# A change to a kernel

A Trainium2 kernel in raw Bass. Each change is traced through the code before it is run; then its result is given, and at the end why.

## The inputs

From the reference program:

~~~python
kernel_name = 'mk_decoder_postln_d1_seqx_r4_19af16'
~~~

The reference program's inputs, by name, type and shape:

~~~text
x: float32 [32, 128, 256]
ctx_2048: float32 [32, 128, 512]
mask_BxS2_fk1: float32 [32, 128]
L0_attn_Wq: float32 [256, 256]
L0_attn_Wk: float32 [256, 256]
L0_attn_Wv: float32 [256, 256]
L0_attn_conv_q: float32 [256, 4]
L0_attn_conv_k: float32 [256, 4]
L0_attn_conv_v: float32 [256, 4]
L0_attn_Wb: float32 [256, 4]
L0_attn_fir_s: float32 [256, 3]
L0_attn_fir_m: float32 [256, 15]
L0_attn_fir_l: float32 [256, 64]
L0_attn_gW1: float32 [5376, 512]
L0_attn_gb1: float32 [512]
L0_attn_gW2: float32 [512, 20]
L0_attn_gb2: float32 [20]
L0_attn_log_tau: float32 [4]
L0_attn_eps_logit: float32 [4, 5]
L0_attn_norm_w: float32 [64]
L0_attn_Wo: float32 [256, 256]
L0_xattn_W_src: float32 [512, 512]
L0_xattn_b_src: float32 [512]
L0_xattn_W_tgt: float32 [256, 256]
L0_xattn_b_tgt: float32 [256]
L0_xattn_W_out: float32 [256, 512]
L0_xattn_b_out: float32 [256]
L0_ffn_w_router: float32 [8, 256]
L0_ffn_wg: float32 [8, 256, 352]
L0_ffn_wu: float32 [8, 256, 352]
L0_ffn_wd: float32 [8, 352, 256]
L0_ffn_wg_s: float32 [256, 352]
L0_ffn_wu_s: float32 [256, 352]
L0_ffn_wd_s: float32 [352, 256]
~~~

## The kernel

This version passes the check below. Parts that the changes do not touch are left out, as marked.

~~~python
import math
import concourse.bass as bass
from concourse import mybir
from contextlib import ExitStack, contextmanager
B, L, D = 32, 128, 256
H, DV = 4, 64
NP = 5
TAPS = 4
FIRS = (3, 15, 64)
CTX = 512
XH, XD = 8, 32
GH = 512
NE, EH = 8, 352
KD = D // 128
BLK = 512
BB = BLK // L
NBLK = B * L // BLK
CB = 32
NC = L // CB
# ... lines 20 to 24 left out
HT = -(-EH // 128)
HR = [min(128, EH - 128 * t) for t in range(HT)]
# ... lines 27 to 32 left out
HK = DV // FC
# ... lines 34 to 60 left out
def staged_pair_loop(eng, count, *stages):
    most = max(lag for _, lag in stages)
    fill = most + most % 2 + 2
    def turn(n):
        for step, lag in stages:
            if 0 <= n - lag < count:
                step((n - lag) // 2, (n - lag) % 2)
    for n in range(fill):
        turn(n)
    with eng.Fori(fill // 2, count // 2) as j:
        for u in range(2):
            for step, lag in stages:
                step(j + (u - lag) // 2, (u - lag) % 2)
    for n in range(count, count + most):
        turn(n)
def overlapped_pairs(eng, count, *steps):
    pairs = count // 2
    first = min(lag for _, _, lag in steps)
    last = max(lag for _, _, lag in steps)
    def turn(j):
        for step, u, lag in steps:
            if 0 <= j - lag < pairs:
# ... lines 83 to 85 left out
    with eng.Fori(last + 1, pairs + first) as j:
        for step, u, lag in steps:
            step(j - lag, u)
    for j in range(pairs + first, pairs + last):
# ... lines 90 to 92 left out
def is_early(j, u, count):
    return isinstance(j, int) and 2 * j + u < count
# ... lines 95 to 97 left out
    def signal(name):
        taken.append(nc.alloc_semaphore(name))
        return taken[-1]
# ... lines 101 to 117 left out
def build_constants(nc, M):
    with signals(nc) as signal, ExitStack() as ctx:
# ... lines 120 to 129 left out
        def _(sp):
# ... lines 131 to 133 left out
            sp.dma_start(norm_w[0:DV, :], M.norm_w_dram).then_inc(loaded, 16)
            sp.dma_start(norm_w[DV:128, :], M.norm_w_dram).then_inc(loaded, 16)
# ... lines 136 to 180 left out
def project(nc, M):
# ... lines 182 to 184 left out
    with signals(nc) as signal, ExitStack() as ctx:
        def sb(name, shape):
            return ctx.enter_context(nc.sbuf_tensor(name, shape, fp32))
# ... lines 188 to 201 left out
        GPART = DV // NBLK
        gsum = sb("gate_rows", [80, GPART, GH])
        gpart = sb("gate_part", [80, 2, GPART, GH])
        psum = ctx.enter_context(nc.psum_tensor("proj_psum", [128, 8, BLK], fp32))
# ... lines 206 to 233 left out
        def _(sp):
# ... lines 235 to 239 left out
            def load_x(j, u):
# ... lines 241 to 247 left out
            pair_loop(sp, NBLK, load_x)
        @block.tensor
        def _(pe):
# ... lines 251 to 259 left out
            def derived(j, u):
# ... lines 261 to 264 left out
                for q in range(BB):
                    tok = slice(q * L, q * L + L)
# ... lines 267 to 274 left out
                for g in range(BB // 2):
                    pe.wait_ge(v_kept, 2 * n + g)
                    for q in (2 * g, 2 * g + 1):
                        for t in range(KD):
                            at = (q % 2) * D + t * 128
                            mm = pe.transpose(psum[:, V_BANK, at:at + 128],
# ... lines 281 to 283 left out
                    for q in (2 * g, 2 * g + 1):
                        for h in range(H):
                            rows = slice((h % 2) * DV, (h % 2) * DV + DV)
                            at = (2 * (q % 2) + h // 2) * L
                            kT = qkv[rows, u, KD + h // 2, q * L:q * L + L]
                            mm = pe.matmul(psum[:, G_BANK + h % 2, at:at + L], kT, kT, start=True, stop=True)
# ... lines 290 to 294 left out
        def _(act):
# ... lines 296 to 329 left out
            def store_qk(j, u):
                act.wait_ge(silu_done, NT * (2 * j + u) + 2 * KD)
                for i, dst in enumerate((M.qT_dram, M.kT_dram)):
                    act.dma_start(dst[:, bass.ds((2 * j + u) * BLK, BLK)].rearrange("(k p) n -> p k n", p=128),
                                  qkv[:, u, KD * i:KD * i + KD, :]).then_inc(qk_stored[u], 16)
            def store_decays(j, u):
                n = 2 * j + u
                act.wait_ge(nd_done, BB * (n + 1))
                for c in range(NC):
                    rows = slice(c * CB, c * CB + CB)
                    act.dma_start(M.nd_dram[bass.ds(BB * n, BB), :, rows, :].rearrange("b h t c -> t (b h) c"),
                                  ndG[rows, u, :, :, rows].rearrange("t b h c -> t (b h) c")).then_inc(nd_stored[u], 16)
                act.dma_start(M.ndg_dram[bass.ds(BB * n, BB)].rearrange("b t n -> t b n"),
                              ndG[:, u, :, :, :].rearrange("t b h c -> t b (h c)")).then_inc(nd_stored[u], 16)
            staged_pair_loop(act, NBLK, (convolved, 0), (store_qk, 0), (small, 1), (store_decays, 2))
            for u in range(2):
                act.wait_ge(qk_stored[u], 32 * (NBLK // 2))
                act.wait_ge(nd_stored[u], 16 * (NC + 1) * (NBLK // 2))
        @block.vector
        def _(dve):
            dve.memset(headsel[:, :], 0.0).then_inc(taps_step, 1)
            dve.wait_ge(taps_step, 1)
            dve.memset(headsel[0:DV, 0:1], 1.0)
            dve.memset(headsel[DV:128, 1:2], 1.0).then_inc(sel_set, 1)
# ... lines 354 to 372 left out
            def decays(j, u):
# ... lines 374 to 395 left out
                dve.wait_ge(nd_stored[u], 16 * (NC + 1) * j)
# ... lines 397 to 437 left out
def invert_and_filter(nc, M):
    NFIR = len(FIRS)
    with signals(nc) as signal, ExitStack() as ctx:
        def sb(name, shape):
            return ctx.enter_context(nc.sbuf_tensor(name, shape, fp32))
        def sem(name):
            return signal(name)
        nd = sb("neg_decay_blocks", [128, NC, CB, CB])
        inv = sb("inverses", [128, NC, CB, CB])
        prod = sb("products", [128, 2, 2, (CB - 1) * (CB - 1)])
        toep = sb("toep", [REACH, 2, NFIR, QUART, TC])
        window = sb("window", [REACH, 2, NQ, B, FC])
        psum = ctx.enter_context(nc.psum_tensor("fir_psum", [128, 2, FC, NQ * B], fp32))
# ... lines 451 to 457 left out
        blank = sem("window_blank")
# ... lines 459 to 464 left out
        def _(sp):
            sp.dma_start(nd[:, :, :, :], M.nd_dram.rearrange("b h (c i) j -> (b h) c i j", i=CB)).then_inc(nd_in, 16)
            sp.wait_ge(blank, 2)
# ... lines 468 to 494 left out
            for g in range(2):
                sp.wait_ge(inv_row[g], CB - 1)
            sp.dma_start(M.inv_dram.rearrange("b h (c i) j -> (b h) c i j", i=CB), inv[:, :, :, :]).then_inc(inv_stored, 16)
            sp.wait_ge(inv_stored, 16)
        @block.gpsimd
        def _(pool):
            pool.memset(toep[:, :, :, :, :], 0.0).then_inc(blank, 1)
            pool.memset(window[:, :, :, :, :], 0.0).then_inc(blank, 1)
# ... lines 503 to 527 left out
        def _(dve):
            dve.memset(inv[:, :, :, :], 0.0).then_inc(inv_set, 1)
            dve.wait_ge(inv_set, 1)
            for c in range(NC):
                ins = dve.memset(inv[:, c, :, :].rearrange("p k i -> p (k i)")[:, 0:CB * CB:CB + 1], 1.0)
            ins.then_inc(inv_set, 1)
            dve.wait_ge(inv_set, 2)
            dve.wait_ge(nd_in, 16)
            for i in range(1, CB):
                for g in range(2):
                    blocks = slice(2 * g, 2 * g + 2)
                    if i > 1:
                        dve.wait_ge(inv_row[g], i - 1)
                    p = prod[:, g, :, 0:i * i].rearrange("p c (k j) -> p c k j", j=i)
                    dve.tensor_tensor(p, inv[:, blocks, 0:i, 0:i], wide(nd[:, blocks, i, 0:i], [128, 2, i, i], 2),
                                      ALU.mult).then_inc(inv_mul[g], 1)
                for g in range(2):
                    blocks = slice(2 * g, 2 * g + 2)
                    dve.wait_ge(inv_mul[g], i)
                    p = prod[:, g, :, 0:i * i].rearrange("p c (k j) -> p c k j", j=i)
                    dve.tensor_reduce(inv[:, blocks, 0:i, i], p, AX.X, ALU.add).then_inc(inv_row[g], 1)
def mix_paths(nc, M):
    P, W, PW = 2, DV * H, 2 * DV * H
    PAIRS = B // P
    with signals(nc) as signal, ExitStack() as ctx:
        def sb(name, shape):
            return ctx.enter_context(nc.sbuf_tensor(name, shape, fp32))
        qT = sb("qT_tiles", [128, KD, P * L])
        kT = sb("kT_tiles", [128, KD, P * L])
        xT = sb("xT_tiles", [128, KD, P * L])
# ... lines 558 to 564 stand in the diff
        sq = sb("path_squares", [128, P, NP, D])
        stat = sb("path_stats", [128, 2, P, NP * H, 4])
        statT = sb("path_statsT", [80, P * L])
        hid = sb("gate_hiddenT", [128, GH // 128, P * L])
        lg = sb("gate_logits", [128, P, H, NP])
        ex = sb("gate_exps", [128, P, NP, H])
        hsum = sb("gate_sums", [128, 4, P, H])
        mean_sq = sb("mixed_mean_squares", [128, 2, P * H])
        mix_r = sb("mixed_inverse_norms", [128, P * H])
        own = sb("own_weighted_value", [128, P, D])
        mixed = sb("mixed", [128, P, D])
        mixT = sb("mixedT", [128, KD, P * L])
        y = sb("residual", [128, P, D])
        bn = sb("ln_stats", [128, P, 6])
        mv = sb("ln_mean_var", [128, P, 2])
        ln_r = sb("ln_inverse_std", [128, P])
        ln_s = sb("ln_shift", [128, P])
        gw1x = sb("gate_w1_x", [128, KD, GH])
        carrier = sb("carrier", [128, 1])
        psum = ctx.enter_context(nc.psum_tensor("mix_psum", [128, 8, 512], fp32))
        EVEN, ODD, CROSS, SOLVE, GATE, TAIL = 0, 1, 2, 4, 5, 7
# ... lines 586 to 592 stand in the diff
        cross_mm = signal("cross_mm")
        rows_mm = signal("solution_rows_mm")
        solved_mm = signal("delta_mm")
        masked = signal("scores_masked")
        cross_kept = signal("cross_kept")
        row_kept = signal("solution_rows_kept")
        rhs_made = signal("rhs_made")
        delta_kept = signal("delta_kept")
        delta_squared = signal("delta_squared")
        paths_squared = signal("paths_squared")
        ssq_made = signal("squares_summed")
        norms_made = signal("norms_made")
        statsT_mm = signal("statsT_mm")
        statT_kept = signal("statT_kept")
        hidden_x_mm = signal("hidden_x_mm")
        hidden_mm = signal("hidden_mm")
        gelu_done = signal("gelu_done")
        logits_mm = signal("logits_mm")
        logits_step = signal("logits_step")
        shifted = signal("logits_shifted")
        exps_done = signal("exps_done")
        probs_step = signal("probs_step")
        probs_done = signal("probs_done")
        own_weighted = signal("own_paths_weighted")
        weighted = signal("paths_weighted")
        mix_step = signal("mix_step")
        mix_summed = signal("mix_summed")
        mix_squared = signal("mix_squared")
        norm_step = signal("mix_norm_step")
        mean_made = signal("mix_mean_squares_made")
        mix_power = signal("mix_power_done")
        mix_scaled = signal("mix_scaled")
        mixT_mm = signal("mixT_mm")
        mixT_kept = signal("mixT_kept")
        output_mm = signal("output_mm")
        ln_step = signal("ln_step")
        residual_kept = signal("residual_kept")
        var_made = signal("ln_var_made")
        ln_power = signal("ln_power_done")
        shift_made = signal("ln_shift_made")
        x1_done = signal("x1_done")
        block = ctx.enter_context(nc.Block())
        def pairs(j, u):
            return bass.ds(P * (2 * j + u), P)
        def tile(j, u, t):
            return P * (2 * j + u) + t
        @block.sync
# ... lines 640 to 657 stand in the diff
                sp.dma_start(xT[:, :, :], M.xT_dram[:, cols].rearrange("(k p) n -> p k n", p=128)).then_inc(gate_in, 16)
            def load_x(j, u):
# ... lines 660 to 670 stand in the diff
                        rows = slice((h % 2) * DV, (h % 2) * DV + DV)
                        at = (2 * t + h // 2) * L
                        cols = slice(t * L, t * L + L)
                        mm = pe.matmul(psum[:, EVEN + h % 2, at:at + L], kT[rows, h // 2, cols], qT[rows, h // 2, cols],
                                       start=True, stop=True)
# ... lines 676 to 681 stand in the diff
                for t in range(P):
                    for h in range(H):
                        at = h * (L - CB)
                        mm = pe.matmul(psum[0:L - CB, CROSS + t, at:at + L - CB], nd[:, t, h, 0:L - CB],
                                       inv[:, t, h, CB:L], start=True, stop=True)
                mm.then_inc(cross_mm, 1)
            def solve_rows(c):
                rows = slice(c * CB, c * CB + CB)
# ... lines 690 to 696 stand in the diff
                    pe.wait_ge(row_kept, NC * i + c)
# ... lines 698 to 704 stand in the diff
            def delta_rows(j, u):
                i = 2 * j + u
                pe.wait_ge(row_kept, NC * (i + 1))
                pe.wait_ge(masked, i + 1)
                for t in range(P):
                    for h in range(H):
                        at = t * W + h * DV
                        mm = pe.matmul(psum[:, DELTA, at:at + DV], att[:, t, h, :], xs[:, u, at:at + DV], start=True, stop=True)
                mm.then_inc(solved_mm, 1)
            def statsT(j, u):
                i = 2 * j + u
                pe.wait_ge(norms_made, i + 1)
                for t in range(P):
                    mm = pe.transpose(psum[0:80, STATT, t * L:t * L + L], stat[:, u, t, :, :].rearrange("p a s -> p (a s)"),
                                      M.ident[:, :])
                mm.then_inc(statsT_mm, 1)
            def hidden_x(m):
                def step(j, u):
                    i = 2 * j + u
                    if m == 0:
                        pe.wait_ge(gate_in, 16 * (i + 1))
                    if m == 0 and not is_early(j, u, 1):
                        pe.wait_ge(gelu_done, 2 * i - 1)
                    if m == 2:
                        pe.wait_ge(gelu_done, 2 * i)
                    at = (m % 2) * P * L
                    for k in range(KD):
                        mm = pe.matmul(psum[:, GATE + m // 2, at:at + P * L], gw1x[:, k, m * 128:m * 128 + 128], xT[:, k, :],
                                       start=(m % 2 == 0 and k == 0), stop=False)
                    mm.then_inc(hidden_x_mm, 1)
                return step
            def hidden_stats(g):
                def step(j, u):
                    i = 2 * j + u
                    if g == 0:
                        pe.wait_ge(statT_kept, i + 1)
                    for m in (2 * g, 2 * g + 1):
                        at = (m % 2) * P * L
                        mm = pe.matmul(psum[:, GATE + g, at:at + P * L], M.gw1s[:, m * 128:m * 128 + 128], statT[:, :],
                                       start=False, stop=(m % 2 == 1))
                    mm.then_inc(hidden_mm, 1)
                return step
            def logits(j, u):
                i = 2 * j + u
                pe.wait_ge(gelu_done, 2 * (i + 1))
                for t in range(P):
                    for m in range(GH // 128):
                        mm = pe.matmul(psum[:, LOGITS, t * H * NP:t * H * NP + H * NP], hid[:, m, t * L:t * L + L],
                                       M.gw2[:, m, :], start=(m == 0), stop=(m == GH // 128 - 1))
                mm.then_inc(logits_mm, 1)
            def mixedT(j, u):
                i = 2 * j + u
                pe.wait_ge(mix_scaled, i + 1)
                pe.wait_ge(residual_kept, i)
                for t in range(P):
                    for k in range(KD):
                        at = k * P * L + t * L
                        mm = pe.transpose(psum[:, TAIL, at:at + L], mixed[:, t, k * 128:k * 128 + 128], M.ident[:, :])
                mm.then_inc(mixT_mm, 1)
            def output(j, u):
                i = 2 * j + u
                pe.wait_ge(mixT_kept, i + 1)
                for t in range(P):
                    for k in range(KD):
                        mm = pe.matmul(psum[:, TAIL, t * D:t * D + D], mixT[:, k, t * L:t * L + L], M.wo[:, k, :],
# ... lines 770 to 779 stand in the diff
                i = 2 * j + u
                act.wait_ge(delta_kept, i + 1)
                act.activation(sq[:, :, 3, :], delta[:, u, :, :], ACT.Square).then_inc(delta_squared, 1)
# ... lines 783 to 792 stand in the diff
            def keep_rows(c):
                rows = slice(c * CB, c * CB + CB)
                def step(j, u):
                    i = 2 * j + u
                    act.wait_ge(rows_mm, NC * i + c + 1)
                    act.activation(xs[rows, u, :], psum[rows, SOLVE, :], ACT.Copy).then_inc(row_kept, 1)
                return step
            def square_paths(j, u):
                i = 2 * j + u
                act.wait_ge(ssq_made, i)
                for t in range(P):
                    act.activation(sq[:, t, 0:3, :].rearrange("p f (k c) -> p (f k) c", c=FC),
                                   filtered_tile(M, tile(j, u, t)), ACT.Square)
                act.activation(sq[:, :, 4, :].rearrange("p b (k c) -> p b k c", c=FC),
                               M.value[:, :, pairs(j, u), :].rearrange("p k b c -> p b k c"), ACT.Square).then_inc(paths_squared, 1)
            def norms(j, u):
                i = 2 * j + u
                act.wait_ge(ssq_made, i + 1)
                act.activation(stat[:, u, :, :, 3], stat[:, u, :, :, 1], ACT.Sqrt).then_inc(norms_made, 1)
            def copy_stats(j, u):
                i = 2 * j + u
                act.wait_ge(statsT_mm, i + 1)
                act.wait_ge(hidden_mm, 2 * i)
                act.activation(statT[:, :], psum[0:80, STATT, 0:P * L], ACT.Copy).then_inc(statT_kept, 1)
            def gelu(g):
                def step(j, u):
                    i = 2 * j + u
                    act.wait_ge(hidden_mm, 2 * i + g + 1)
                    act.wait_ge(logits_mm, i)
                    for m in (2 * g, 2 * g + 1):
                        at = (m % 2) * P * L
                        a = act.activation(hid[:, m, :], psum[:, GATE + g, at:at + P * L], ACT.Gelu, bias=M.gb1[:, m:m + 1])
                    a.then_inc(gelu_done, 1)
                return step
            def exps(j, u):
                i = 2 * j + u
                act.wait_ge(shifted, i + 1)
                act.wait_ge(weighted, i)
                act.activation(ex[:, :, :, :].rearrange("p b f h -> p b h f"), lg[:, :, :, :], ACT.Exp).then_inc(exps_done, 1)
            def square_mix(j, u):
                i = 2 * j + u
                act.wait_ge(mix_summed, i + 1)
                act.wait_ge(x1_done, i)
                act.activation(y[:, :, :], mixed[:, :, :], ACT.Square).then_inc(mix_squared, 1)
            def copy_mixed(j, u):
                i = 2 * j + u
                act.wait_ge(mixT_mm, i + 1)
                act.wait_ge(output_mm, i)
                act.activation(mixT[:, :, :].rearrange("p k t -> p (k t)"), psum[:, TAIL, :], ACT.Copy).then_inc(mixT_kept, 1)
            def normalize(j, u):
                i = 2 * j + u
                act.wait_ge(shift_made, i + 1)
                for t in range(P):
                    a = act.activation(value_tile(M, tile(j, u, t)), chunks(y[:, t, :]), ACT.Identity, scale=ln_r[:, t:t + 1],
# ... lines 847 to 855 stand in the diff
                return ap.rearrange("p (h d) -> p h d", d=DV)
            def mask_scores(j, u):
                i = 2 * j + u
                dve.wait_ge(scores_mm, i + 1)
                dve.wait_ge(solved_mm, i)
                dve.tensor_tensor(att[:, :, :, :].rearrange("p u (a b) t -> p b (u a) t", b=2),
                                  psum[:, EVEN:ODD + 1, :].rearrange("p b (a t) -> p b a t", t=L),
                                  wide(wide(M.causal[:, :], [128, 2 * P, L], 1), [128, 2, 2 * P, L], 1),
                                  ALU.mult).then_inc(masked, 1)
            def scale_delta(j, u):
                i = 2 * j + u
                dve.wait_ge(solved_mm, i + 1)
                if not is_early(j, u, 2):
                    dve.wait_ge(mix_summed, i - 1)
                dve.tensor_tensor(heads(delta[:, u, :, :].rearrange("p b w -> p (b w)")), heads(psum[:, DELTA, :]),
                                  wide(M.rq[:, pairs(j, u), :].rearrange("p b h -> p (b h)"), [128, P * H, DV], 2),
                                  ALU.mult).then_inc(delta_kept, 1)
            def path_sums(t):
                def step(j, u):
                    i = 2 * j + u
                    if not is_early(j, u, 2):
                        dve.wait_ge(statsT_mm, i - 1)
                    fir, val = filtered_heads(M, tile(j, u, t)), value_heads(M, tile(j, u, t))
                    for s, mag in ((0, False), (2, True)):
                        dve.tensor_reduce(stat[:, u, t, 0:12, s], fir, AX.XY, ALU.add, apply_absolute_value=mag)
                        dve.tensor_reduce(stat[:, u, t, 16:20, s], val, AX.XY, ALU.add, apply_absolute_value=mag)
                return step
            def delta_sums(j, u):
                i = 2 * j + u
                dve.wait_ge(delta_kept, i + 1)
                for s, mag in ((0, False), (2, True)):
                    dve.tensor_reduce(stat[:, u, :, 12:16, s], delta[:, u, :, :].rearrange("p b (h d) -> p b h d", d=DV),
                                      AX.X, ALU.add, apply_absolute_value=mag)
            def square_sums(j, u):
# ... lines 890 to 892 left out
                dve.tensor_reduce(stat[:, u, :, :, 1], sq[:, :, :, :].rearrange("p b f (h d) -> p b (f h) d", d=DV),
                                  AX.X, ALU.add).then_inc(ssq_made, 1)
            def shift_logits(j, u):
# ... lines 896 to 909 left out
            def probabilities(j, u):
# ... lines 911 to 925 left out
            def sum_paths(j, u):
# ... lines 927 to 936 left out
            def mix_norm(j, u):
# ... lines 938 to 942 left out
                dve.tensor_scalar(mean_sq[:, 1, :], mean_sq[:, 0, :], 1.0 / DV, 1e-5, ALU.mult, ALU.add).then_inc(mean_made, 1)
            def scale_mix(j, u):
                i = 2 * j + u
                dve.wait_ge(mix_power, i + 1)
                own = heads(mixed[:, :, :].rearrange("p b w -> p (b w)"))
                dve.tensor_tensor(own, own, wide(mix_r[:, :], [128, P * H, DV], 2), ALU.mult).then_inc(mix_scaled, 1)
            def residual(j, u):
                i = 2 * j + u
                dve.wait_ge(output_mm, i + 1)
                dve.wait_ge(x_in, 16 * (i + 1))
                dve.tensor_tensor(y[:, :, :].rearrange("p b w -> p (b w)"), psum[:, TAIL, :],
                                  x[:, :, :].rearrange("p b w -> p (b w)"), ALU.add).then_inc(residual_kept, 1)
                dve.wait_ge(residual_kept, i + 1)
                for t in range(P):
                    ins = dve.bn_stats(bn[:, t, :], y[:, t, :])
                ins.then_inc(ln_step, 1)
                dve.wait_ge(ln_step, 2 * i + 1)
                dve.memset(carrier[:, :], 0.0)
                for t in range(P):
                    ins = dve.bn_aggr(mv[:, t, :], bn[:, t, :])
                ins.then_inc(ln_step, 1)
                dve.wait_ge(ln_step, 2 * i + 2)
                dve.tensor_scalar(mv[:, :, 1], mv[:, :, 1], 1e-5, None, ALU.add).then_inc(var_made, 1)
            def ln_shift(j, u):
                i = 2 * j + u
                dve.wait_ge(ln_power, i + 1)
# ... lines 969 to 980 stand in the diff
                if not is_early(j, u, 2):
                    pool.wait_ge(solved_mm, i - 1)
                for t in range(P):
                    n = tile(j, u, t)
                    ins = pool.tensor_tensor(xs[:, u, t * W:t * W + W].rearrange("p (h k c) -> p h k c", k=HK, c=FC), value_heads(M, n),
                                             over_chunks(M.beta_r[:, bass.ds(n, 1), :].rearrange("p b h -> p (b h)"), H),
                                             ALU.mult)
                ins.then_inc(rhs_made, 1)
            def weight(j, u):
                i = 2 * j + u
                pool.wait_ge(probs_done, i + 1)
                for t in range(P):
                    n = tile(j, u, t)
                    def prob(f0, nf):
                        return over_chunks(ex[:, t, f0:f0 + nf, :].rearrange("p f h -> p (f h)"), nf * H)
                    def split(ap):
                        return ap.rearrange("p (h k c) -> p h k c", k=HK, c=FC)
                    for out, paths, f0, nf in ((split(delta[:, u, t, :]), split(delta[:, u, t, :]), 3, 1),
                                               (split(own[:, t, :]), value_heads(M, n), 4, 1),
                                               (filtered_heads(M, n), filtered_heads(M, n), 0, 3)):
                        ins = pool.tensor_tensor(out, paths, prob(f0, nf), ALU.mult)
                ins.then_inc(own_weighted, 1)
                pool.wait_ge(own_weighted, i + 1)
                pool.tensor_tensor(delta[:, u, :, :], delta[:, u, :, :], own[:, :, :], ALU.add).then_inc(weighted, 1)
            def mix_inverse(j, u):
                i = 2 * j + u
                pool.wait_ge(mean_made, i + 1)
                pool.wait_ge(mix_scaled, i)
                pool.tensor_tensor(mix_r[:, :], mean_sq[:, 1, :], M.minus_half[:, 0:1].broadcast_to([128, P * H]),
                                   ALU.pow).then_inc(mix_power, 1)
            def ln_inverse(j, u):
                i = 2 * j + u
                pool.wait_ge(var_made, i + 1)
# ... lines 1014 to 1020 stand in the diff
    with signals(nc) as signal, ExitStack() as ctx:
        def sb(name, shape):
            return ctx.enter_context(nc.sbuf_tensor(name, shape, fp32))
        def pair(name):
            return [signal(f"{name}{u}") for u in range(2)]
        w_src = sb("w_src", [128, NK, 2 * D])
        w_tgt = sb("w_tgt", [128, KD, D])
        w_out = sb("w_out", [128, 2 * KD, D])
        w_router = sb("w_router", [128, KD, NE])
        b_key = sb("b_key", [128, KD])
        b_tgt = sb("b_tgt", [128, KD])
        b_val = sb("b_val", [128, D])
        b_out = sb("b_out", [128, D])
        cT = sb("ctxT_tile", [128, 2, NK, L])
        mrow = sb("mask_row", [128, 2, L])
        mcol = sb("mask_col", [128, 2, 1])
        shut = sb("mask_shut", [128, 2, L])
        x1 = sb("x1_tile", [128, 2, D])
        x1b = sb("x1_plus_bias", [128, 2, D])
        x1T = sb("x1T_tile", [128, 2, KD, L])
        keyT = sb("keyT", [128, 2, KD, L])
        qryT = sb("queryT", [128, 2, KD, L])
        vraw = sb("value_raw", [128, 2, D])
        val = sb("value_ones", [128, 2, XH, XD + 1])
        sc = sb("scores", [128, 2, XH, L])
# ... lines 1046 to 1048 left out
        upd = sb("update", [128, 2, D])
# ... lines 1050 to 1058 left out
        psum = ctx.enter_context(nc.psum_tensor("attend_psum", [128, 2, 2, 512], fp32))
# ... lines 1060 to 1072 left out
        scores_mm = pair("scores_mm")
# ... lines 1074 to 1122 left out
        def _(pe):
# ... lines 1124 to 1151 left out
            def scores(j, u):
                pe.wait_ge(queries_kept[u], j + 1)
                pe.wait_ge(scores_ev[1 - u], j + u)
                for h in range(XH):
                    rows = slice((h % 4) * XD, (h % 4) * XD + XD)
                    at = (h // 4) * 2 * L
                    mm = pe.matmul(spsum[:, h % 4, at:at + L], qryT[rows, u, h // 4, :],
                                   keyT[rows, u, h // 4, :], start=True, stop=True)
                mm.then_inc(scores_mm[u], 1)
# ... lines 1161 to 1180 left out
            def output(j, u):
# ... lines 1182 to 1198 left out
            overlapped_pairs(pe, B, (turn_x2, 0, 2), (turn_x2, 1, 2), (keys, 0, 0), (router, 0, 2), (router, 1, 2),
                             (low, 0, 1), (keys, 1, 0), (low, 1, 1), (high, 0, 1), (high, 1, 1),
                             (queries, 0, 0), (average, 0, 1), (average, 1, 1), (turn_update, 0, 1), (queries, 1, 0),
                             (turn_update, 1, 1), (output, 0, 1), (scores, 0, 0), (output, 1, 1), (output_x1, 0, 0),
                             (scores, 1, 0), (output_x1, 1, 0))
        @block.scalar
        def _(act):
# ... lines 1206 to 1218 left out
            def exps(j, u):
# ... lines 1220 to 1258 left out
            overlapped_pairs(act, B, (copy_x2, 0, 2), (copy_x2, 1, 2), (exps, 1, 1), (copy_probs, 0, 1), (copy_probs, 1, 1),
                             (mask_values, 0, 0), (copy_update, 0, 1), (copy_x1, 0, -1), (mask_values, 1, 0),
                             (copy_update, 1, 1), (copy_x1, 1, -1), (exps, 0, 0))
# ... lines 1262 to 1264 left out
        def _(dve):
# ... lines 1266 to 1271 left out
            def keep_keys(j, u):
                dve.wait_ge(front_mm[u], NF * j + 1)
                dve.wait_ge(scores_mm[u], j)
# ... lines 1275 to 1292 left out
            def scale_scores(j, u):
                dve.wait_ge(scores_mm[u], j + 1)
# ... lines 1295 to 1313 left out
            def residual(j, u):
# ... lines 1315 to 1324 left out
            def normalize(j, u):
# ... lines 1326 to 1329 left out
            def keep_logits(j, u):
                n = 2 * j + u
                dve.wait_ge(back_mm[u], NB * j + 7)
                dve.tensor_copy(M.logits[:, bass.ds(n, 1), :].rearrange("p b e -> p (b e)"), psum[:, u, BACK, 0:NE]
                                ).then_inc(back_ev[u], 1)
            overlapped_pairs(dve, B, (keep_keys, 0, 0), (keep_logits, 0, 2), (keep_logits, 1, 2), (copy_probs, 0, 1),
                             (keep_keys, 1, 0), (copy_probs, 1, 1), (keep_queries, 0, 0),
                             (divide, 0, 1), (divide, 1, 1), (keep_queries, 1, 0), (residual, 0, 1),
                             (scale_scores, 0, 0), (residual, 1, 1), (keep_residual, 0, 0), (normalize, 0, 1),
                             (normalize, 1, 1), (scale_scores, 1, 0), (keep_residual, 1, 0), (masks, 0, -1), (masks, 1, -1))
# ... lines 1340 to 1355 left out
class SharedExpert:
    GATE, UP, DOWN = 0, 1, 4
    def __init__(self, nc, M, signal, ctx, name, first):
        def sb(what, shape):
            return ctx.enter_context(nc.sbuf_tensor(f"{name}_{what}", shape, fp32))
        self.M, self.first = M, first
# ... lines 1362 to 1364 left out
        self.psum = ctx.enter_context(nc.psum_tensor(f"{name}_psum", [128, 6, BLK], fp32))
# ... lines 1366 to 1371 left out
    def load(self, sp, i):
        if i >= 2:
            sp.wait_ge(self.chunk_mm, HT * (i - 1))
        at = (self.first + i) * BLK
        sp.dma_start(self.x2T[:, i % 2, :, :], self.M.x2T_dram[:, at:at + BLK].rearrange("(k p) n -> p k n", p=128)
                     ).then_inc(self.x2T_in[i % 2], 16)
    def chunk(self, pe, i, t):
        c, rows = HT * i + t, slice(0, HR[t])
# ... lines 1380 to 1383 left out
        for bank, w in ((self.GATE, self.M.wg), (self.UP, self.M.wu)):
            for k in range(KD):
                mm = pe.matmul(self.psum[rows, 2 * (c % 2) + bank, :], w[:, NE, k, t * 128:t * 128 + HR[t]],
                               self.x2T[:, i % 2, k, :], start=(k == 0), stop=(k == KD - 1))
        mm.then_inc(self.chunk_mm, 1)
    def silu(self, act, i, t):
        c, rows = HT * i + t, slice(0, HR[t])
# ... lines 1391 to 1393 left out
        act.activation(self.gate[rows, c % 2, :], self.psum[rows, 2 * (c % 2) + self.GATE, :], ACT.Silu
                       ).then_inc(self.silu_done, 1)
    def hidden(self, dve, i, t):
        c, rows = HT * i + t, slice(0, HR[t])
# ... lines 1398 to 1400 left out
        dve.tensor_tensor(self.hidT[rows, i % 2, t, :], self.psum[rows, 2 * (c % 2) + self.UP, :],
                          self.gate[rows, c % 2, :], ALU.mult).then_inc(self.hid_done, 1)
    def down(self, pe, i):
        pe.wait_ge(self.hid_done, HT * (i + 1))
        for g in range(2):
            if i >= 1:
                pe.wait_ge(self.base_done, 2 * i + g - 1)
            for q in (2 * g, 2 * g + 1):
                at = (q % 2) * D
                for t in range(HT):
                    mm = pe.matmul(self.psum[:, self.DOWN + g, at:at + D], self.hidT[0:HR[t], i % 2, t, q * L:q * L + L],
# ... lines 1412 to 1418 left out
def route(nc, M):
    with signals(nc) as signal, ExitStack() as ctx:
        def sb(name, shape, dt=fp32):
            return ctx.enter_context(nc.sbuf_tensor(name, shape, dt))
        share = SharedExpert(nc, M, signal, ctx, "early", 0)
        ones = sb("ones", [128, 128])
        before = sb("before", [128, 128])
# ... lines 1426 to 1428 left out
        exps = sb("router_exps", [128, B, NE])
# ... lines 1430 to 1480 left out
        def _(act):
            for i in range(EARLY):
                for t in range(HT):
                    share.silu(act, i, t)
                if i == 1:
                    act.wait_ge(asked, 1)
                    act.activation(exps[:, :, :], diff[:, :, :], ACT.Exp).then_inc(answered, 1)
                    act.activation(pr[:, 1, :], d2[:, :], ACT.Exp).then_inc(answered, 1)
        @block.vector
        def _(dve):
# ... lines 1491 to 1498 left out
            lg = M.logits[:, :, :]
# ... lines 1500 to 1561 left out
            link(dve.tensor_reduce(rsum[:, :], exps[:, :, :], AX.X, ALU.add))
# ... lines 1563 to 1568 left out
            for i in range(2):
                link(dve.tensor_tensor(M.weight[:, :, i], pr[:, i, :], rsum[:, :], ALU.mult))
# ... lines 1571 to 1599 left out
def experts(nc, M):
    with signals(nc) as signal, ExitStack() as ctx:
        def sb(name, shape):
            return ctx.enter_context(nc.sbuf_tensor(name, shape, fp32))
        def pair(name):
            return [signal(f"{name}{u}") for u in range(2)]
        rows = sb("unit_rows", [128, 2, D])
# ... lines 1607 to 1611 left out
        psum = ctx.enter_context(nc.psum_tensor("unit_psum", [128, 2, 4, 512], fp32))
        TURN, GATE, UP, DOWN = range(4)
# ... lines 1614 to 1626 left out
        def _(sp):
            def load(j, u):
                sp.wait_ge(turned[u], j)
                sp.dma_start(rows[:, u, :], M.rows_dram[bass.ds((2 * j + u) * L, L), :]).then_inc(rows_in[u], 16)
            pair_loop(sp, SLOT_TILES, load)
        @block.tensor
        def _(pe):
# ... lines 1634 to 1638 left out
            def turn_rows(j, u):
                pe.wait_ge(rows_in[u], 16 * (j + 1))
                pe.wait_ge(hidT_done[u], j)
                for k in range(KD):
                    mm = pe.transpose(psum[:, u, TURN, k * L:k * L + L], rows[:, u, k * 128:k * 128 + 128], M.ident[:, :])
# ... lines 1644 to 1667 left out
            staged_pair_loop(pe, SLOT_TILES, (choose("down"), 3), (choose("gate_up"), 1), (down, 3), (turn_hidden, 2),
                             (gate_up, 1), (turn_rows, 0))
        @block.scalar
        def _(act):
# ... lines 1672 to 1690 left out
            staged_pair_loop(act, SLOT_TILES, (copy_hidden, 2), (silu, 1), (copy_rows, 0), (store, 3))
# ... lines 1692 to 1694 left out
        def _(dve):
# ... lines 1696 to 1703 left out
            staged_pair_loop(dve, SLOT_TILES, (multiply, 1), (copy_out, 2))
def combine(nc, M, out):
    NBUF = 8
    G = 4
    LATE = SHARED - EARLY
    with signals(nc) as signal, ExitStack() as ctx:
        def sb(name, shape):
            return ctx.enter_context(nc.sbuf_tensor(name, shape, fp32))
# ... lines 1712 to 1737 left out
        def _(pool):
            def power(q):
                cols = slice(G * q, G * q + G)
                pool.wait_ge(var_done, q + 1)
                pool.tensor_tensor(rstd[:, cols], var[:, cols], M.minus_half[:, 0:1].broadcast_to([128, G]), ALU.pow
# ... lines 1743 to 1771 left out
        def _(dve):
# ... lines 1773 to 1777 left out
            def sum_rows(b):
                r = b % NBUF
                dve.wait_ge(gathered[r], 32 * (b // NBUF + 1))
                for i in range(2):
                    dve.scalar_tensor_tensor(out=M.x2[:, b, :] if i else M.base[:, b, :], in0=got[:, r, i, :],
                                             scalar=M.weight[:, b, i:i + 1], in1=M.base[:, b, :], op0=ALU.mult,
# ... lines 1784 to 1787 left out
            def ask_power(q):
                cols = slice(G * q, G * q + G)
                dve.tensor_scalar(var[:, cols], mv[:, cols, 1], 1e-5, None, ALU.add).then_inc(var_done, 1)
            def shifts(q):
                cols = slice(G * q, G * q + G)
                dve.wait_ge(rstd_done, q + 1)
                dve.scalar_tensor_tensor(out=shift[:, cols], in0=mv[:, cols, 0], scalar=-1.0, in1=rstd[:, cols],
# ... lines 1795 to 1821 left out
def program(nc, M, out):
    with ExitStack() as ctx:
        def sb(name, shape, dt=fp32):
            return ctx.enter_context(nc.sbuf_tensor(name, shape, dt))
        M.value = sb("value", [128, NFC, B, FC])
        M.ident = sb("ident", [128, 128])
        M.minus_half = sb("minus_half", [128, 1])
# ... lines 1829 to 1851 left out
        M.logits = sb("router_logits", [128, B, NE])
        M.weight = sb("expert_weight", [128, B, 2])
        M.place = sb("row_of_token", [128, 2, B], mybir.dt.uint32)
        M.expert_of = sb("expert_of_unit", [128, SLOT_TILES], mybir.dt.uint32)
        M.x2 = sb("x2", [128, B, D])
        M.wg = sb("wg", [128, NE + 1, KD, EH])
        M.wu = sb("wu", [128, NE + 1, KD, EH])
        M.wd = sb("wd", [128, NE + 1, HT, D])
        attend(nc, M)
        M.base = M.value[:, :, :, :].rearrange("p k b c -> p (k b c)").rearrange("p (b d) -> p b d", d=D)
# ... lines 1862 to 1864 left out
def kernel(**inputs):
# ... lines 1866 to 1879 left out
    stat_scale = np.array([[1 / DV], [1 / DV], [1 / DV], [1.0]] * (H * NP), np.float32)
    arrays = dict(
# ... lines 1882 to 1884 left out
        fir=fir, gw1=f["attn_gW1"], gw1s=f["attn_gW1"][D:].reshape(H * NP * 4, DV, GH),
        gb1=f["attn_gb1"].reshape(GH // 128, 128).T, gw2=f["attn_gW2"], gb2=f["attn_gb2"],
        log_tau=f["attn_log_tau"], eps_logit=f["attn_eps_logit"],
        norm_w=f["attn_norm_w"].reshape(DV, 1), wo=f["attn_Wo"], stat_scale=stat_scale,
# ... lines 1889 to 1894 left out
    M = Memory()
# ... lines 1896 to 1901 left out
    M.x_dram, M.xT_dram, M.ctxT_dram, M.mask_dram = ap["x"], ap["xT"], ap["ctxT"], ap["mask"]
    M.mask_col_dram, M.b_key_dram = ap["mask_col"], ap["b_key"]
    M.wq_dram, M.wk_dram, M.wv_dram, M.wb_dram = ap["wq"], ap["wk"], ap["wv"], ap["wb"]
    M.conv_q_dram, M.conv_k_dram, M.conv_v_dram = ap["conv_q"], ap["conv_k"], ap["conv_v"]
    M.fir_dram, M.gw1_dram, M.gw1s_dram, M.gb1_dram = ap["fir"], ap["gw1"], ap["gw1s"], ap["gb1"]
    M.gw2_dram, M.gb2_dram, M.log_tau, M.eps_logit = ap["gw2"], ap["gb2"], ap["log_tau"], ap["eps_logit"]
    M.norm_w_dram, M.wo_dram, M.stat_scale_dram = ap["norm_w"], ap["wo"], ap["stat_scale"]
    M.w_srcT_dram, M.b_src_dram, M.w_tgtT_dram, M.b_tgt_dram = ap["w_srcT"], ap["b_src"], ap["w_tgtT"], ap["b_tgt"]
    M.w_outT_dram, M.b_out_dram, M.w_routerT_dram = ap["w_outT"], ap["b_out"], ap["w_routerT"]
    M.wg_dram, M.wu_dram, M.wd_dram = ap["wg"], ap["wu"], ap["wd"]
    M.wg_s_dram, M.wu_s_dram, M.wd_s_dram = ap["wg_s"], ap["wu_s"], ap["wd_s"]
    M.qT_dram = nc.dram_tensor("qT", [D, tokens], fp32).ap()
    M.kT_dram = nc.dram_tensor("kT", [D, tokens], fp32).ap()
    M.nd_dram = nc.dram_tensor("nd", [B, H, L, CB], fp32).ap()
    M.ndg_dram = nc.dram_tensor("ndg", [B, L, H * L], fp32).ap()
    M.inv_dram = nc.dram_tensor("inv", [B, H, L, CB], fp32).ap()
    M.x2T_dram = nc.dram_tensor("x2T", [D, tokens], fp32).ap()
    M.rows_dram = nc.dram_tensor("rows", [SLOT_TILES * L, D], fp32).ap()
    M.outs_dram = nc.dram_tensor("outs", [SLOT_TILES * L, D], fp32).ap()
# ... lines 1921 to 1924 left out
~~~

## The check

Each version is built for the chip and then run in the instruction-level simulator with its race detector on. The run must end, and the outputs must be finite and agree with the reference within bounds. A version can fail by a data race, a semaphore race, a deadlock, NaN or inf, wrong values, a read of memory that it has not written, or a refusal by the build. The simulator fills memory that was never written with NaN and refuses most reads of bytes that still belong to an earlier tile.

## Change 1, to the kernel above

~~~diff
--- before.py
+++ after.py
@@ -558,7 +558,7 @@
         x = sb("x_tiles", [128, P, D])
         nd = sb("neg_decay_gram", [128, P, H, L])
         inv = sb("inv_tiles", [128, P, H, L])
-        solver = sb("solver_blocks", [128, P, H, L])
+        solver = sb("solver_blocks", [128, 2, P, H, L])
         att = sb("causal_scores", [128, P, H, L])
         xs = sb("beta_r_v_to_solution", [128, 2, PW])
         delta = sb("delta_path", [128, 2, P, W])
@@ -586,7 +586,9 @@
         DELTA, STATT, LOGITS = EVEN, CROSS, CROSS + 1
         gw1x_in = signal("gate_w1_x_in")
         blank = signal("inverses_blank")
-        solve_in = signal("solve_tiles_in")
+        keys_in = signal("qk_tiles_in")
+        grams_in = signal("gram_tiles_in")
+        solver_in = [signal(f"solver_blocks_in{u}") for u in range(2)]
         gate_in = signal("gate_tiles_in")
         x_in = signal("x_tiles_in")
         scores_mm = signal("scores_mm")
@@ -640,18 +642,29 @@
         def _(sp):
             sp.dma_start(gw1x[:, :, :], M.gw1_dram[0:D, :].rearrange("(k p) n -> p k n", p=128)).then_inc(gw1x_in, 16)
             sp.wait_ge(blank, 2)
-            def load_solve(j, u):
+            def load_keys(j, u):
                 cols = bass.ds(P * L * (2 * j + u), P * L)
-                sp.wait_ge(rows_mm, NC * (2 * j + u))
-                sp.dma_start(kT[:, :, :], M.kT_dram[:, cols].rearrange("(k p) n -> p k n", p=128)).then_inc(solve_in, 16)
-                sp.dma_start(qT[:, :, :], M.qT_dram[:, cols].rearrange("(k p) n -> p k n", p=128)).then_inc(solve_in, 16)
+                sp.wait_ge(scores_mm, 2 * j + u)
+                sp.dma_start(kT[:, :, :], M.kT_dram[:, cols].rearrange("(k p) n -> p k n", p=128)).then_inc(keys_in, 16)
+                sp.dma_start(qT[:, :, :], M.qT_dram[:, cols].rearrange("(k p) n -> p k n", p=128)).then_inc(keys_in, 16)
+            def inverse_rows(j, u, c):
+                rows = slice(c * CB, c * CB + CB)
+                return M.inv_dram[pairs(j, u), :, rows, :].rearrange("b h t c -> t (b h) c")
+            def load_grams(j, u):
+                sp.wait_ge(cross_mm, 2 * j + u)
                 sp.dma_start(nd[:, :, :, :].rearrange("p b h c -> p b (h c)"),
-                             M.ndg_dram[pairs(j, u)].rearrange("b t n -> t b n")).then_inc(solve_in, 16)
+                             M.ndg_dram[pairs(j, u)].rearrange("b t n -> t b n")).then_inc(grams_in, 16)
                 for c in range(NC):
                     rows = slice(c * CB, c * CB + CB)
-                    for blocks in (inv, solver):
-                        sp.dma_start(blocks[rows, :, :, rows].rearrange("t b h c -> t (b h) c"),
-                                     M.inv_dram[pairs(j, u), :, rows, :].rearrange("b h t c -> t (b h) c")).then_inc(solve_in, 16)
+                    sp.dma_start(inv[rows, :, :, rows].rearrange("t b h c -> t (b h) c"),
+                                 inverse_rows(j, u, c)).then_inc(grams_in, 16)
+            def load_solver(j, u):
+                if not is_early(j, u, 2):
+                    sp.wait_ge(rows_mm, NC * (2 * j + u - 1))
+                for c in range(NC):
+                    rows = slice(c * CB, c * CB + CB)
+                    sp.dma_start(solver[rows, u, :, :, rows].rearrange("t b h c -> t (b h) c"),
+                                 inverse_rows(j, u, c)).then_inc(solver_in[u], 16)
             def load_gate(j, u):
                 cols = bass.ds(P * L * (2 * j + u), P * L)
                 sp.wait_ge(hidden_x_mm, GH // 128 * (2 * j + u))
@@ -660,11 +673,12 @@
                 cols = bass.ds(P * L * (2 * j + u), P * L)
                 sp.wait_ge(residual_kept, 2 * j + u)
                 sp.dma_start(x[:, :, :], M.x_dram[cols, :].rearrange("(b t) n -> t b n", t=L)).then_inc(x_in, 16)
-            staged_pair_loop(sp, PAIRS, (load_gate, 1), (load_solve, 0), (load_x, 3))
+            staged_pair_loop(sp, PAIRS, (load_solver, 1), (load_keys, 1), (load_gate, 1), (load_x, 3), (load_grams, 0))
         @block.tensor
         def _(pe):
             def scores(j, u):
                 i = 2 * j + u
+                pe.wait_ge(keys_in, 2 * 16 * (i + 1))
                 pe.wait_ge(delta_kept, i)
                 for t in range(P):
                     for h in range(H):
@@ -676,6 +690,7 @@
                 mm.then_inc(scores_mm, 1)
             def cross_blocks(j, u):
                 i = 2 * j + u
+                pe.wait_ge(grams_in, (1 + NC) * 16 * (i + 1))
                 if not is_early(j, u, 2):
                     pe.wait_ge(statT_kept, i - 1)
                     pe.wait_ge(shifted, i - 1)
@@ -690,7 +705,7 @@
                 def step(j, u):
                     i = 2 * j + u
                     if c == 0:
-                        pe.wait_ge(solve_in, (3 + 2 * NC) * 16 * (i + 1))
+                        pe.wait_ge(solver_in[u], NC * 16 * (j + 1))
                         pe.wait_ge(rhs_made, i + 1)
                     if c == 1:
                         pe.wait_ge(cross_kept, i + 1)
@@ -698,7 +713,7 @@
                     for t in range(P):
                         for h in range(H):
                             at = t * W + h * DV
-                            mm = pe.matmul(psum[rows, SOLVE, at:at + DV], solver[:, t, h, rows], xs[:, u, at:at + DV],
+                            mm = pe.matmul(psum[rows, SOLVE, at:at + DV], solver[:, u, t, h, rows], xs[:, u, at:at + DV],
                                            start=True, stop=True)
                     mm.then_inc(rows_mm, 1)
                 return step
@@ -770,10 +785,10 @@
                                        start=(k == 0), stop=(k == KD - 1))
                 mm.then_inc(output_mm, 1)
             pe.wait_ge(gw1x_in, 16)
-            staged_pair_loop(pe, PAIRS, (hidden_x(2), 2), (output, 4), (statsT, 2), (solve_rows(2), 1), (hidden_x(3), 2),
-                             (hidden_stats(0), 2), (hidden_stats(1), 2), (solve_rows(3), 1), (logits, 2), (hidden_x(0), 1),
-                             (delta_rows, 1), (solve_rows(0), 0), (hidden_x(1), 1), (cross_blocks, 0), (scores, 0),
-                             (mixedT, 3), (solve_rows(1), 0))
+            staged_pair_loop(pe, PAIRS, (solve_rows(0), 1), (hidden_x(2), 2), (hidden_x(3), 2), (solve_rows(1), 1),
+                             (mixedT, 4), (output, 4), (statsT, 2), (scores, 1), (hidden_stats(0), 2), (solve_rows(2), 1),
+                             (hidden_stats(1), 2), (solve_rows(3), 1), (logits, 2), (hidden_x(0), 1), (delta_rows, 1),
+                             (cross_blocks, 0), (hidden_x(1), 1))
         @block.scalar
         def _(act):
             def square_delta(j, u):
@@ -783,10 +798,11 @@
             def keep_cross(j, u):
                 i = 2 * j + u
                 act.wait_ge(cross_mm, i + 1)
-                act.wait_ge(rows_mm, NC * i)
+                if not is_early(j, u, 2):
+                    act.wait_ge(rows_mm, NC * (i - 1))
                 for c in range(1, NC):
                     rows = slice(0, c * CB)
-                    a = act.activation(solver[rows, :, :, c * CB:c * CB + CB],
+                    a = act.activation(solver[rows, u, :, :, c * CB:c * CB + CB],
                                        psum[rows, CROSS:CROSS + P, 0:H * (L - CB)].rearrange("p b (h c) -> p b h c", h=H)[:, :, :, (c - 1) * CB:c * CB],
                                        ACT.Copy)
                 a.then_inc(cross_kept, 1)
@@ -847,9 +863,9 @@
                                        bias=ln_s[:, t:t + 1])
                 a.then_inc(x1_done, 1)
             act.wait_ge(blank, 2)
-            staged_pair_loop(act, PAIRS, (normalize, 5), (square_mix, 4), (exps, 3), (square_paths, 2), (square_delta, 2),
-                             (keep_rows(0), 1), (keep_cross, 1), (copy_mixed, 4), (norms, 2), (keep_rows(1), 1),
-                             (copy_stats, 2), (keep_rows(2), 1), (gelu(0), 2), (gelu(1), 2), (keep_rows(3), 1))
+            staged_pair_loop(act, PAIRS, (square_delta, 1), (keep_cross, 0), (keep_rows(0), 0), (copy_mixed, 3), (norms, 1),
+                             (keep_rows(1), 0), (copy_stats, 1), (gelu(0), 1), (keep_rows(2), 0), (gelu(1), 1),
+                             (keep_rows(3), 0), (normalize, 3), (square_mix, 2), (exps, 1), (square_paths, 0))
         @block.vector
         def _(dve):
             def heads(ap):
@@ -969,12 +985,12 @@
                 dve.wait_ge(x1_done, i)
                 dve.scalar_tensor_tensor(out=ln_s[:, :], in0=mv[:, :, 0], scalar=-1.0, in1=ln_r[:, :], op0=ALU.mult,
                                          op1=ALU.mult).then_inc(shift_made, 1)
-            staged_pair_loop(dve, PAIRS, (probabilities, 3), (scale_delta, 2), (scale_mix, 4), (delta_sums, 2),
-                             (square_sums, 2), (path_sums(0), 1), (residual, 4), (mask_scores, 1), (ln_shift, 4),
-                             (sum_paths, 3), (path_sums(1), 0), (shift_logits, 2), (mix_norm, 3))
+            staged_pair_loop(dve, PAIRS, (residual, 4), (sum_paths, 3), (ln_shift, 4), (mask_scores, 1), (path_sums(1), 0),
+                             (shift_logits, 2), (mix_norm, 3), (probabilities, 2), (scale_delta, 1), (scale_mix, 3),
+                             (delta_sums, 1), (square_sums, 1), (path_sums(0), 0))
         @block.gpsimd
         def _(pool):
-            pool.memset(solver[:, :, :, :], 0.0).then_inc(blank, 1)
+            pool.memset(solver[:, :, :, :, :], 0.0).then_inc(blank, 1)
             pool.memset(inv[:, :, :, :], 0.0).then_inc(blank, 1)
             def make_rhs(j, u):
                 i = 2 * j + u
@@ -1014,7 +1030,7 @@
                 pool.wait_ge(x1_done, i)
                 pool.tensor_tensor(ln_r[:, :], mv[:, :, 1], M.minus_half[:, 0:1].broadcast_to([128, P]), ALU.pow
                                    ).then_inc(ln_power, 1)
-            staged_pair_loop(pool, PAIRS, (make_rhs, 0), (weight, 3), (ln_inverse, 4), (mix_inverse, 3))
+            staged_pair_loop(pool, PAIRS, (ln_inverse, 4), (make_rhs, 0), (mix_inverse, 3), (weight, 2))
 def attend(nc, M):
     SCALE = 1.0 / math.sqrt(XD)
     NK = CTX // 128
~~~

### Trace

1. Hunks in order.
- `solver` gains a leading dim of 2: 4096 more bytes per partition.
- `solve_in` becomes `keys_in`, `grams_in` and `solver_in[0..1]`.
- SP's `load_solve` splits into `load_keys` (kT, qT), `load_grams` (nd, inv) and `load_solver` (solver[u]), with a new order.
- PE: `scores`, `cross_blocks` and `solve_rows` get the new waits, `solver` is indexed by `u`, and the order is new.
- ACT: `keep_cross` gets a relaxed wait and writes slot u; every lag is new.
- DVE and Pool: new orders and lags, and a wider memset.

2. Loop bounds. `PAIRS` = 16. The largest lags are SP 3, PE 4, ACT 3, DVE 4, Pool 4, so `fill` is 6 everywhere. The dynamic loop is `Fori(3, 8)`, turns 6 to 15. The smallest symbolic index is 2, at turn 6 with lag 4, so every `is_early(j, u, 2)` case falls in the unrolled turns. `u` stays a Python integer, so `solver_in[u]` resolves.

3. Can a DMA semaphore be met by a mixture of transfers? `load_keys(i)` first does `sp.wait_ge(scores_mm, 2 * j + u)`. Scores(i-1) had waited for 32·i, the full count so far, so only one pair of transfers is in flight. `load_grams(i)` waits `cross_mm` ≥ i, and cross(i-1) waited for 80·i, where 1+NC = 5 transfers of 16. For the solver, i = 0 uses semaphore 0 and i = 1 semaphore 1. Load 2 waits `rows_mm` ≥ 4, met only after solve_rows(0) waited `solver_in[0]` ≥ 64. Load 15 waits 56, the end of solve 13. All waits are for full counts.

4. Are kT, qT, nd and inv safe to overwrite? Only `scores` reads kT and qT, and `scores_mm` sits on its last matmul. Only `cross_blocks` reads nd and inv. TensorE matmuls complete in program order, as the Trainium skill says in its TensorE page, so the last increment covers the rest.

5. Solver slots. Slot u at pair i was last read by solve(i-2), which ends at `rows_mm` = NC·(i-1). Both `load_solver` and `keep_cross` wait for exactly that. For i = 0 and 1 each has passed `blank` ≥ 2, after the memset of both slots. The DMA writes diagonal blocks. `keep_cross` writes rows 0 to 32c of column block c, which is disjoint. `solve_rows(0)` waits for the DMA and `solve_rows(1)` waits `cross_kept`. Columns 0:32 need only the diagonal block and zeros. No byte is unwritten.

6. The CROSS/STATT bank and the CROSS+1/LOGITS bank. PE turn n runs solve1(n-1), statsT(n-2), logits(n-2), cross(n). Cross(n-1) results must be read before statsT(n-2) overwrites them: solve1(n-1) waits `cross_kept` ≥ n beforehand. Cross(n) waits `statT_kept` ≥ n-1, the read of statsT(n-2), and `shifted` ≥ n-1, the read of logits(n-2). Turn 1: cross(1) is early, after solve1(0) saw `cross_kept` 1, and no statsT has run yet. Turn 2: statsT(0) follows solve1(1). The reordering preserves the bank.

7. EVEN/ODD/DELTA. Scores(n-1) waits `delta_kept` ≥ n-1, mask(n-1) waits `scores_mm`, delta_rows(n-1) waits `masked` ≥ n, scale_delta(n-1) reads, and scores(n) waits for it. SOLVE: delta_rows waits for all four `row_kept` before the next solve0.

8. GATE banks. hidden_x(0) for n-1 in turn n waits `gelu_done` ≥ 2n-3, which is gelu0 of n-2, and hidden_x(1) follows it. hidden_x(2) for n-2 waits 2n-4, gelu1 of n-3. Only m = 0 or 2 at k = 0 sets start, and each bank's group closes in hidden_stats before the next start: hidden_stats(0)(n-2) precedes hidden_x(0)(n-1). The accumulation bits are not cleared mid-group.

9. TAIL. mixedT(n-4) waits `residual_kept` ≥ n-4, and output waits `mixT_kept`. DVE residual(n-4) waits `output_mm` ≥ n-3.

10. Does `sq` lose data with square_paths at lag 0? ACT turn n ends with square_paths(n), waiting `ssq_made` ≥ n. Turn n+1 starts square_delta(n), behind that same wait. DVE square_sums(n) comes in turn n+1, after both; its own wait lines are left out. `stat[u]`: path_sums(n) waits `statsT_mm` ≥ n-1, the reader two pairs back. Both path_sums halves now run in turn n, before square_sums(n) in turn n+1, so the norms and statsT chain sees them.

11. `delta`, `ex`, `y`, `mixed`. scale_delta(n-1) reuses the slot of n-3 and waits `mix_summed` ≥ n-2, satisfied by sum_paths(n-3) earlier in the turn. exps(n-1) waits `weighted` ≥ n-1. For `y`, normalize(n-3) precedes square_mix(n-2) on ACT, which waits `x1_done` ≥ n-2; mix_norm(n-2) then precedes residual(n-2) on DVE. For `mixed`, residual(n-4) waits on output(n-4), hence on mixedT(n-4), before sum_paths(n-3) writes.

12. Is there a circular wait? Take the middle turn n = 8. PE: solve0(7) needs solver 7 and make_rhs(7) from Pool turn 7. hidden_x(2), (3) of 6 need gelu1(5). solve1(7) needs keep_cross(7) and keep0(7), in ACT turn 7. That turn began with square_delta(6), fed by DVE turn 7. mixedT(4) needs scale_mix(4), DVE turn 7. ACT then runs copy_mixed(4), norms(6), keep1(7), copy_stats(6), gelu0(6), keep2(7), gelu1(6), keep3(7). PE supplies mixedT(4), statsT(6), hidden_stats(0), solve2, hidden_stats(1), solve3 in the matching order.

13. The rest of that turn. DVE turn 8 runs residual(4) from output(4), sum_paths(5) from weight(5) in Pool turn 7, and ln_shift(4) from Pool's first step of turn 8. Then come mask(7) from scores(7), path_sums(1)(8) from statsT(6), and shift_logits(6) from logits(6). ACT turn 7 ends: normalize(4) after ln_shift(4), square_mix(5) after sum_paths(5), exps(6) after shift_logits(6), square_paths(7). DVE continues with mix_norm(5), probabilities(6), and scale_delta(7) from delta_rows(7). Pool's make_rhs(8) needs solved 6, mix_inverse(5) follows mix_norm(5), and weight(6) follows probabilities(6). square_sums(7) needs square_delta(7), the first step of ACT turn 8. Every edge goes forward.

14. SP at turn 8. load_keys(7) needs scores(6). load_gate(7) needs hidden_x(3) of 6, which PE reaches after solve0(7), already loaded. load_x(5) needs residual(4), reached before PE needs grams 8. load_grams(8) needs cross(7). No cycle. At the start, load_grams(0) needs only `blank`; cross(0), keep_cross(0) and PE turn 1 follow. The drain turns drop steps without adding waits.

15. Operands. The solver DMA view merges (b h), leaving partition plus two dims. `keep_cross` has three free dims. The memset has five dims, contiguous, like the `toep` memset on Pool. Printed mix_paths tensors come to about 66 KB per partition after growth, but the persistent tensors are partly left out, so the total cannot be formed.

16. Weighing. No fault follows from the printed lines. Riskiest is `keep_cross` writing `solver[rows, u, ...]` one pair ahead of the solve, closed by `act.wait_ge(rows_mm, NC * (i - 1))` and `cross_kept`. Residual doubt lies in SBUF space and in the left-out DVE waits. The forecast is a pass.

Verdict before the run: it passes the check (chance of passing: 84 in 100).

### Result

The version passed the check. It also gave the right result on a Trainium2 chip.

## Why change 1 passed

A near version failed with a semaphore race:

~~~text
SemaphoreRace: SP (I-2593) increments semaphore 104:solver_blocks_in from 64 to 80 and is not ordered after PE (I-2843)'s wait for it >= 64, which can be met by SP (I-2578) (incremented it to 16), SP (I-2579) (incremented it to 32), SP (I-2580) (incremented it to 48), SP (I-2581) (incremented it to 64) and also by SP (I-2579) (incremented it to 32), SP (I-2580) (incremented it to 48), SP (I-2581) (incremented it to 64) and this update: on hardware the wait may pass after either.
~~~

From that version to this one:

~~~diff
--- before.py
+++ after.py
@@ -589,5 +589,5 @@
         keys_in = signal("qk_tiles_in")
         grams_in = signal("gram_tiles_in")
-        solver_in = signal("solver_blocks_in")
+        solver_in = [signal(f"solver_blocks_in{u}") for u in range(2)]
         gate_in = signal("gate_tiles_in")
         x_in = signal("x_tiles_in")
@@ -665,5 +665,5 @@
                     rows = slice(c * CB, c * CB + CB)
                     sp.dma_start(solver[rows, u, :, :, rows].rearrange("t b h c -> t (b h) c"),
-                                 inverse_rows(j, u, c)).then_inc(solver_in, 16)
+                                 inverse_rows(j, u, c)).then_inc(solver_in[u], 16)
             def load_gate(j, u):
                 cols = bass.ds(P * L * (2 * j + u), P * L)
@@ -706,5 +706,5 @@
                     i = 2 * j + u
                     if c == 0:
-                        pe.wait_ge(solver_in, NC * 16 * (i + 1))
+                        pe.wait_ge(solver_in[u], NC * 16 * (j + 1))
                         pe.wait_ge(rhs_made, i + 1)
                     if c == 1:
~~~

The fragile place is the completion count of `load_solver`. The buffer has two slots, so two loads can be in flight: `load_solver` for pair 1 skips its wait because `is_early(j, u, 2)` holds, and later loads wait only for `rows_mm` to reach `NC * (2 * j + u - 1)`.

The near version counted both slots on one semaphore. Its message shows this: PE's wait for 64 could be met by the four increments to 16, 32, 48 and 64, or by the last three with the one to 80. `NC` is 4, so the fifth increment is pair 1's first block load, and pair 0's first block might not have landed.

Here `.then_inc(solver_in[u], 16)` and `pe.wait_ge(solver_in[u], NC * 16 * (j + 1))` keep the slots apart. Pair 2 reuses semaphore 0 only after `rows_mm` is 4, so after solve 0 had waited for 64. `keys_in` and `grams_in` stay single because `scores_mm` and `cross_mm` hold back the next load until the previous full count was waited for.

The deciding rule is in the message, and the Trainium skill's DMA page states it too: two DMAs in flight must not share a semaphore when a wait counts only one of them; one is needed per in-flight slot. The near version was not run on a chip; by that page it could read stale blocks.

The trace in hindsight. The forecast was right. Step 3 decided it: semaphore 0 for pair 0, semaphore 1 for pair 1, reuse by pair 2 only at `rows_mm` ≥ 4, and by pair 15 at 56. Recounted, these hold, as do the loop bounds, the `gelu_done` counts and the 66 KB of local tensors. Step 5 closes the other new risk, slot reuse by `keep_cross`. Step 10 rested partly on the left-out wait of `square_sums`, and step 11 on the unprinted wait in `mix_norm`. The pass settles the doubts about SBUF space and about those waits for the checker, and the chip run gave the right result.

To carry over. When a loaded buffer goes from one slot to two and its load may run a pair ahead, check that each slot's DMAs count on their own semaphore, and that the slot's next load waits for something that follows the full-count wait.
